# A change to a kernel

A Trainium2 kernel in raw Bass. Each change is traced through the code before it is run; then its result is given, and at the end why.

## The inputs

The reference program's inputs, by name, type and shape:

~~~text
x: float32 [12500, 96]
src: int32 [200000]
dst: int32 [200000]
edge_attr_17: float32 [200000, 17]
L0_gnn_W1: float32 [96, 17]
L0_gnn_b1: float32 [96]
L0_gnn_W2: float32 [96, 96]
L0_gnn_b2: float32 [96]
L0_gnn_Ws: float32 [96, 96]
L0_gnn_bs: float32 [96]
L0_gnn_Wn: float32 [96, 96]
L0_gnn_bn: float32 [96]
L1_gnn_Wp1: float32 [96, 96]
L1_gnn_bp1: float32 [96]
L1_gnn_Ws1: float32 [96, 96]
L1_gnn_Wn1: float32 [96, 96]
L1_gnn_b1: float32 [96]
L1_gnn_Wp2: float32 [96, 96]
L1_gnn_bp2: float32 [96]
L1_gnn_Ws2: float32 [96, 96]
L1_gnn_Wn2: float32 [96, 96]
L1_gnn_b2: float32 [96]
~~~

## The kernel

This version passes the check below. Parts that the changes do not touch are left out, as marked.

~~~python
from contextlib import ExitStack
import numpy as np
import concourse.bass as bass
from concourse import mybir
ALU = mybir.AluOpType
ACT = mybir.ActivationFunctionType
AX = mybir.AxisListType
F32 = mybir.dt.float32
BF16 = mybir.dt.bfloat16
I32 = mybir.dt.int32
F8 = mybir.dt.float8e4
P = 128
N, E, D, ED = 12500, 200000, 96, 17
T = -(-E // P)
EP = P * T
G = 28
# ... lines 17 to 19 left out
GQ = 4
# ... lines 21 to 24 left out
NBLK = -(-N // P)
# ... lines 26 to 29 left out
NC = len(SIZES)
# ... lines 31 to 36 left out
D1 = D + 1
# ... lines 38 to 51 left out
def build_by_partition(nc, memory, signals, src, dst, ea, x_rows, x_pm, xT, w1z, b1, w2a, wsa, wn, wpsa, out):
    def sb(name, shape, dt=F32):
        return memory.enter_context(nc.sbuf_tensor(name, shape, dt))
    def sem(name):
        signals.append(memory.enter_context(nc.semaphore(name)))
        return signals[-1]
# ... lines 58 to 69 left out
    dst_i = sb("dst_i", [P, T], I32)
# ... lines 71 to 79 left out
    hot_hi = sb("hot_hi", [P, G, NBLK], BF16)
# ... lines 81 to 84 left out
    b1_sb = sb("b1_sb", [D, 1])
    w2a_sb = sb("w2a_sb", [D1, D])
# ... lines 87 to 134 left out
    ps = [memory.enter_context(nc.psum_tensor(f"ps{i}", [P, 512], F32)) for i in range(8)]
# ... lines 136 to 149 left out
    ends_ready, rows_ready = sem("ends_ready"), sem("rows_ready")
# ... lines 151 to 171 left out
    def flat(ap):
        return ap.rearrange("p c d -> p (c d)")
# ... lines 174 to 197 left out
        for to, of in weights:
# ... lines 199 to 204 left out
        for ph in range(3):
# ... lines 206 to 272 left out
        for ph in range(3):
# ... lines 274 to 352 left out
        for ph in range(3):
# ... lines 354 to 418 left out
        for ph in range(3):
# ... lines 420 to 475 left out
        def chain(ins):
            done[0] += 1
            ins.then_inc(end_step, 1)
            dve.wait_ge(end_step, done[0])
# ... lines 480 to 514 left out
        for ph in range(3):
# ... lines 516 to 629 left out
BG = 14
BE = P * BG
BNB = -(-E // BE)
# ... lines 633 to 635 left out
K = 8
BT = BNB // K
assert BT * K == BNB
SLOTS = 4
B_NG = -(-BG // GQ)
B_TILE = 32
assert B_NG * B_TILE <= P and ED <= B_TILE
B_SIZES = [C] * BT
BNC = len(B_SIZES)
# ... lines 645 to 647 left out
U = 4
ND = K - U
NX = BT * ND
HALO = 48
# ... lines 652 to 667 stand in the diff
    return BGL if isinstance(b, int) and b == BNB - 1 else BG
# ... lines 669 to 680 left out
def build_by_batch(nc, ctx, bounds_f, bounds_i, bounds_ready, fits, regular, regular_ready, src, dst, nxt, prv, far, near,
                   ea, x_rows, x_pm, xT, w1r, b1, w2a, wsa, wn, wpsa, out):
    def sb(name, shape, dt=F32, memory=ctx):
        return memory.enter_context(nc.sbuf_tensor("b_" + name, shape, dt))
    def sem(name):
        return ctx.enter_context(nc.semaphore(name))
# ... lines 687 to 690 left out
    m_tab = [nc.dram_tensor(f"b_m_tab{i}", (NP, D), F32).ap() for i in range(2)]
    m_tab_v = [m.rearrange("(k p) d -> p k d", p=P) for m in m_tab]
# ... lines 693 to 706 stand in the diff
    starts = sb("starts", [P, BNB])
# ... lines 708 to 710 left out
    iota_i = sb("iota_i", [P, P], I32)
# ... lines 712 to 718 stand in the diff
    hot_head = sb("hot_head", [P, 2, P])
    pass_bc = sb("pass_bc", [P, 2, D])
    pass_row = sb("pass_row", [D, P])
    held = sb("held", [D, 2, P + 1])
    held_in = sb("held_in", [P, D])
# ... lines 724 to 734 stand in the diff
    bad = sb("bad", [1, 2])
# ... lines 736 to 754 left out
    wpsa_sb = sb("wpsa_sb", [D1, 2, 2 * D])
# ... lines 756 to 774 stand in the diff
        dup_n = sb("dup_n", [P, 1], F32, early)
        lone = sb("lone", [P, BG], F32, early)
# ... lines 777 to 783 stand in the diff
        place1 = sb("place1", [P, BG], F32, early)
        place_c = sb("place_c", [P, BG], F32, early)
# ... lines 786 to 794 stand in the diff
            prv_i = sb("prv_i", [P, BNB, BG], I32, setup)
            far_i = sb("far_i", [P, BNB, BG], I32, setup)
            is_end = sb("is_end", [P, BNB, BG], F32, setup)
            is_far = sb("is_far", [P, BNB, BG], F32, setup)
# ... lines 799 to 817 stand in the diff
    ps_t = ps[0:2]
    ps_o = [ps[2:4], ps[0:2], ps[0:2]]
# ... lines 820 to 826 left out
    turn_begun, load_begun, store_begun = sem("b_turn_begun"), sem("b_load_begun"), sem("b_store_begun")
# ... lines 828 to 831 left out
    rows_ready, rows_stored = sem("b_rows_ready"), sem("b_rows_stored")
# ... lines 833 to 839 left out
    m_stored, self_stored, new_stored, m3_stored = sem("b_m_stored"), sem("b_self_stored"), sem("b_new_stored"), sem("b_m3_stored")
    near_loaded = sem2("b_near_loaded")
# ... lines 842 to 848 stand in the diff
    hot_ready, pass_ready, keep_copied, step_done, extracted = (sem("b_hot_ready"), sem("b_pass_ready"), sem("b_keep_copied"),
                                                                sem("b_step_done"), sem("b_extracted"))
    last_T, scanned, held_T, held_copied = sem("b_last_T"), sem("b_scanned"), sem("b_held_T"), sem("b_held_copied")
# ... lines 852 to 858 stand in the diff
# ... lines 859 to 861 left out
    rows_copied, carry_made, start_made, carries_set = (sem("b_rows_copied"), sem("b_carry_made"), sem("b_start_made"),
                                                        sem("b_carries_set"))
    bad_ready, bad_found, flag_step = sem("b_bad_ready"), sem("b_bad_found"), sem("b_flag_step")
    def flat(ap):
        return ap.rearrange("p c d -> p (c d)")
    def is_int(v, at):
        return isinstance(v, int) and v == at
    def straight(body, tail, n):
        for J in range(BT):
            for k in range(n):
                body(J, k)
        tail()
    def turns(eng, body, tail, n=K):
        for k in range(n):
            body(0, k)
        with eng.Fori(1, BT - 1) as J:
            for k in range(n):
                body(J, k)
        for k in range(n):
            body(BT - 1, k)
        tail()
    def sync_program(sp):
# ... lines 884 to 890 left out
        for to, of in [(dst_i, dst), (nxt_i, nxt), (prv_i, prv), (far_i, far)]:
            sp.dma_start(flat(to[:, :, :]), of).then_inc(tables_loaded, 16)
        for to, of in [(w1r_sb[:, :], w1r), (b1_sb[:, :], b1), (w2a_sb[:, :], w2a),
                       (wn_sb[:, :, :], wn), (wpsa_sb[:, :, :], wpsa), (wsa_sb[:, :], wsa)]:
# ... lines 895 to 899 left out
        for ph in range(3):
# ... lines 901 to 906 left out
        for ph in range(3):
            base, node_base, turn = ph * BNB, ph * BNC, (ph - 1) * BT
# ... lines 909 to 934 left out
            def store_parts(j):
                sp.wait_ge(split_ready, j + (node_base + 1))
                sp.dma_start(m3_tab[ph][:, b_blocks(j, 1), :, :], m3_out[:, 0:b_size(j), :, :]).then_inc(m3_stored, 16)
            def load_near(d, s):
# ... lines 939 to 964 stand in the diff
                for g in range(B_NG):
                    sp.wait_ge(gathered0[s][g], b_gathers(J, k, b, g))
                    sp.sem_inc(load_begun, 1)
                ahead = k - (K - SLOTS) if last and k >= K - SLOTS else b + SLOTS
# ... lines 969 to 982 left out
                if k % 2 == 0:
                    if not (last and k == K - 2):
# ... lines 985 to 1003 stand in the diff
            def next_parts(i):
                sp.wait_ge(cell_ready, (BT - 1) * CELLS + (turn * CELLS + M3_PARTS[i + 1] // 2))
# ... lines 1006 to 1016 left out
            def body_max(J, u):
                last, later = is_int(J, BT - 1), not is_int(J, 0)
                more = not (last and ph == 2)
                ahead = 0 if last else J + 1
                if last and ph == 1 and u in (1, 3, U):
# ... lines 1022 to 1031 stand in the diff
                        sp.sem_inc(load_begun, 1)
                    sp.dma_start(src_idx[:, u, :], src[:, bass.ds(ahead * (K * BG) + u * BG, BG)]).then_inc(idx_loaded[u], 16)
                if u == 0 and later:
                    for i in range(ND):
# ... lines 1036 to 1042 stand in the diff
                    load_sums(J - 1)
# ... lines 1044 to 1051 left out
                        store_nodes(J - 1)
# ... lines 1053 to 1060 stand in the diff
                        sp.wait_ge(m3_stored, 16 * (node_base + BNC - 2) + 16)
# ... lines 1062 to 1065 left out
                sp.wait_ge(rows_stored, (base + BNB) * 16 + 32)
# ... lines 1067 to 1073 stand in the diff
                if ph < 2:
                    sp.wait_ge(self_stored, 16 * (node_base + BNC) + 16)
                    sp.wait_ge(m3_stored, 16 * (node_base + BNC) + 16)
                if ph == 1:
                    load_parts(ph, len(M3_PARTS) - 2)
                else:
# ... lines 1080 to 1093 stand in the diff
                turns(sp, body_sums, tail)
    def gpsimd_program(pool):
# ... lines 1096 to 1113 left out
        for ph in range(1, 3):
            turn = (ph - 1) * BT
            pool.wait_ge(m_stored, 16 * BNC * ph + 16)
            def body_max(J, u):
# ... lines 1118 to 1136 left out
    def tensor_program(pe):
# ... lines 1138 to 1144 left out
        for ph in range(3):
# ... lines 1146 to 1165 left out
            def nodes_used(j):
                pe.wait_ge(nodeT_copied, j + (node_base + 1))
                for c in range(b_size(j)):
                    at = c if ph == 0 else c % 4
# ... lines 1170 to 1205 left out
            def low_parts(d):
                pe.wait_ge(dup_ready, d + 1)
# ... lines 1208 to 1214 stand in the diff
                for t in range(BG):
# ... lines 1216 to 1258 left out
            def dense(J, u, part):
                unit = J * CELLS + turn * CELLS
                for cell in cells_of(u, part):
                    if cell == CELLS - 1:
                        pe.wait_ge(cell_done, unit + (cell - 1))
                    elif cell >= 4:
# ... lines 1265 to 1280 stand in the diff
                nc.tensor.matmul(ps_chain[0:D, ROW], pass_bc[:, q, :], ident[:, :], start=True, stop=True).then_inc(row_ready, 1)
# ... lines 1282 to 1314 left out
            def x_extract(F):
# ... lines 1316 to 1321 left out
                for i in range(ND):
                    for c in range(XT):
                        mm = nc.tensor.matmul(ps_agg[:, i * D:(i + 1) * D], hot[:, 1, i * XT + c, :], x_ring[:, i * XT + c, :],
                                              start=c == 0, stop=c == XT - 1)
# ... lines 1326 to 1338 stand in the diff
                b = J * K + u
                dense(J, u, 0)
# ... lines 1341 to 1371 left out
            def tail():
# ... lines 1373 to 1401 left out
    def scalar_program(act):
# ... lines 1403 to 1405 left out
        for ph in range(3):
# ... lines 1407 to 1458 left out
            def copy_rows(b, q):
                act.wait_ge(added_up, b + (1 + SLOTS))
                act.wait_ge(rows_stored, b * 16 + 16)
                nc.scalar.activation(rows_out[:, q, :], ps_sum[:, 0:D], ACT.Copy).then_inc(rows_ready, 1)
            def copy_low(d):
# ... lines 1464 to 1470 stand in the diff
                    act.wait_ge(x_stored, d * 48 - 48)
                nc.scalar.activation(comp_sb[:, s, :, :].rearrange("p v c -> p (v c)"), ps_low[:, 0:3 * XT], ACT.Copy
                                     ).then_inc(comp_copied, 1)
            def body_sums(J, k):
# ... lines 1475 to 1487 left out
                if k % 2:
# ... lines 1489 to 1494 stand in the diff
            def copy_heads(n):
                act.wait_ge(head_ready, n + 1)
                nc.scalar.activation(head_add[:, :], ps_chain[:, HEAD], ACT.Copy).then_inc(head_copied, 1)
# ... lines 1498 to 1500 left out
            def x_rows(F):
                for i in range(ND):
                    act.wait_ge(x_back, F * ND + (turn * ND + i + 1))
                    nc.scalar.activation(flat(x_ring[:, i * XT:(i + 1) * XT, :]), ps_x[i][:, 0:XT * D], ACT.Copy).then_inc(x_copied, 1)
                act.wait_ge(acc_turned, F + (turn + 1))
                act.wait_ge(rows_stored, F * (K * 16) + (base * 16 + 16 * U + 16))
# ... lines 1507 to 1524 stand in the diff
                    else:
                        nodes_turned(J - 1)
                        nodes_used(J - 1)
            def tail():
# ... lines 1529 to 1537 left out
            if ph == 0:
                for g in range(B_NG):
# ... lines 1540 to 1546 stand in the diff
        def chain(ins):
            done[0] += 1
            ins.then_inc(table_step, 1)
            dve.wait_ge(table_step, done[0])
# ... lines 1551 to 1556 stand in the diff
        v.memset(hot_carry_x[:, :, :], 0.0)
# ... lines 1558 to 1565 left out
        v.tensor_copy(ps_iota[:, 0:P], iota_i[:, :])
# ... lines 1567 to 1584 stand in the diff
        chain(v.tensor_tensor(cont_rel[:, :], rel[:, :, 0], keep[:, :, 0], ALU.mult))
# ... lines 1586 to 1593 left out
        def prep_linker(d, before):
            at = [before]
# ... lines 1596 to 1600 left out
        def find_doubles(d, b, s, uses):
# ... lines 1602 to 1615 stand in the diff
            link(v.tensor_tensor(same[:, :, :], key[:, HALO:].unsqueeze(2).to_broadcast([P, BG, HALO]), earlier,
# ... lines 1617 to 1619 left out
        def hots_of_nodes(d):
            link = prep_linker(d, 4)
            link(v.tensor_scalar(lone[:, :], dup[:, :], -1.0, 1.0, ALU.mult, ALU.add))
            link(v.scalar_tensor_tensor(low_v[:, :], lo_i[:, :], 1.0, lone[:, :], ALU.add, ALU.mult))
# ... lines 1624 to 1630 stand in the diff
            link = prep_linker(d, PREP_A)
# ... lines 1632 to 1647 left out
        def full_places(d, s):
# ... lines 1649 to 1665 stand in the diff
            def all_hots(b, q):
# ... lines 1667 to 1678 left out
            def linker(j, before):
                at = [before]
# ... lines 1681 to 1747 left out
            def splits(j):
                n, count = b_size(j), [0]
                def link(ins):
                    count[0] += 1
                    ins.then_inc(split_step, 1)
                    dve.wait_ge(split_step, j * 3 + (node_base * 3 + count[0]))
                dve.wait_ge(m_copied, j + (node_base + 1))
                dve.wait_ge(m3_stored, j * 16 + (node_base * 16 + 16))
                link(v.tensor_copy(m3_out[:, 0:n, 0, :], m_sb[:, 0:n, :]))
                link(v.tensor_tensor(t2[:, 0:n, :], m_sb[:, 0:n, :], m3_out[:, 0:n, 0, :], ALU.subtract))
                link(v.tensor_copy(m3_out[:, 0:n, 1, :], t2[:, 0:n, :]))
                v.tensor_tensor(m3_out[:, 0:n, 2, :], t2[:, 0:n, :], m3_out[:, 0:n, 1, :], ALU.subtract).then_inc(split_ready, 1)
            def body_sums(J, k):
# ... lines 1761 to 1778 left out
                    hots_of_nodes(d)
# ... lines 1780 to 1791 stand in the diff
                unit = J * CELLS + turn * CELLS
                for cell in cells_of(u, part):
                    of = ps_cell[cell_bank(cell)][0:D, :]
# ... lines 1795 to 1805 stand in the diff
# ... lines 1806 to 1811 left out
            def scan(J, n, u):
# ... lines 1813 to 1815 left out
                if u:
                    v.tensor_scalar(held[:, q, 0:1], held[:, 1 - q, P:P + 1], 0.0, None, ALU.add).then_inc(held_moved, 1)
                elif is_int(J, 0):
# ... lines 1819 to 1825 stand in the diff
                dve.wait_ge(scanned, n + 1)
# ... lines 1827 to 1842 left out
            def x_sum_up(F):
                dve.wait_ge(rows_copied, F + (turn + 1))
# ... lines 1845 to 1853 stand in the diff
                    dve.wait_ge(extracted, J * U + (turn * U + u))
# ... lines 1855 to 1869 left out
            def body_max(J, u):
# ... lines 1871 to 1891 left out
# ... lines 1892 to 1899 stand in the diff
                if u == 0 and later:
                    x_sum_up(J - 1)
# ... lines 1902 to 1907 stand in the diff
# ... lines 1908 to 1922 left out
# ... lines 1923 to 1930 stand in the diff
# ... lines 1931 to 1943 left out
            if ph == 0:
                turns(dve, body_sums, tail)
# ... lines 1946 to 1951 stand in the diff
        dve.wait_ge(bad_found, 1)
        v.tensor_scalar(bad[:, :], ps[0][0:1, 0:2], 0.0, None, ALU.is_equal).then_inc(flag_step, 1)
# ... lines 1954 to 1957 left out
def build(nc, arrays, out):
    with ExitStack() as ctx:
        def sem(name):
            return ctx.enter_context(nc.semaphore(name))
# ... lines 1962 to 2015 left out
            def chain(ins):
                done[0] += 1
                ins.then_inc(bound_step, 1)
                dve.wait_ge(bound_step, done[0])
# ... lines 2020 to 2056 left out
        full, last = np.split(x, [(BNB - 1) * BE])
        full = full.reshape((BNB - 1, P, BG) + x.shape[1:])
        last = last.reshape((1, P, BGL) + x.shape[1:])
        last = np.concatenate([last, np.repeat(last[:, :, -1:], BG - BGL, 2)], 2)
# ... lines 2061 to 2072 left out
        at, n = i // ND * K + U + i % ND, BG
# ... lines 2074 to 2094 left out
~~~

## The check

Each version is built for the chip and then run in the instruction-level simulator with its race detector on. The run must end, and the outputs must be finite and agree with the reference within bounds. A version can fail by a data race, a semaphore race, a deadlock, NaN or inf, wrong values, a read of memory that it has not written, or a refusal by the build. The simulator fills memory that was never written with NaN and refuses most reads of bytes that still belong to an earlier tile.

## Change 1, to the kernel above

~~~diff
--- before.py
+++ after.py
@@ -652,16 +652,25 @@
 XT = 3
 XS = XT * P
 CELLS = NBLK // 2
-CJ = 5
-CHUNKS = -(-NBLK // CJ)
-ABUF = 5
+CQ = 4
+CHUNKS = -(-CELLS // CQ)
+ABUF = 3
+LBUF = 2
 UNITS = U + 1
 M3_PARTS = [0, 2 * C, 6 * C, 10 * C, 12 * C, NBLK]
 CELL_PARTS = [3, 3, 2, 2]
-assert CHUNKS % ABUF == 0 and CHUNKS == UNITS * (CHUNKS // UNITS) and NBLK % 2 == 0
+assert NBLK % 2 == 0
 def cells_of(u, part):
     at = u * sum(CELL_PARTS) + sum(CELL_PARTS[:part])
     return range(at, min(at + CELL_PARTS[part], CELLS))
+def chunk_cells(g):
+    return range(g % CHUNKS * CQ, min((g % CHUNKS + 1) * CQ, CELLS))
+def cells_through(g):
+    return g // CHUNKS * CELLS + chunk_cells(g)[-1] + 1
+def unit_chunks(u):
+    return range(u * CHUNKS // UNITS, (u + 1) * CHUNKS // UNITS)
+def unit_chunks_done(u, part):
+    return [p for p in range(CHUNKS) if chunk_cells(p)[-1] in cells_of(u, part)]
 def cell_bank(cell):
     return 2 if cell == CELLS - 1 else cell % 4
 def b_steps(b):
@@ -693,14 +702,13 @@
     m3_tab = [nc.dram_tensor(f"b_m3_tab{i}", (P, NBLK, 3, D), BF16).ap() for i in range(2)]
     self_tab = [nc.dram_tensor(f"b_self_tab{i}", (P, NBLK * D), F32).ap() for i in range(2)]
     x1_tab = nc.dram_tensor("b_x1_tab", (P, NBLK * D), F32).ap()
-    low_tab = nc.dram_tensor("b_low_tab", (NX, NBLK * P), BF16).ap()
-    a_tab = nc.dram_tensor("b_a_tab", (NX, P, NBLK * P), BF16).ap()
+    low_tab = nc.dram_tensor("b_low_tab", (NX, CELLS * P), BF16).ap()
     xidx_tab = nc.dram_tensor("b_xidx_tab", (P, NX * XT), I32).ap()
-    xrelq_tab = nc.dram_tensor("b_xrelq_tab", (P, NX * XT), F32).ap()
-    xrel_tab = nc.dram_tensor("b_xrel_tab", (NX, XS + 2), F32).ap()
+    xrelq_tab = nc.dram_tensor("b_xrelq_tab", (P, NX * XT), BF16).ap()
+    xrel_tab = nc.dram_tensor("b_xrel_tab", (NX, XS + 2), BF16).ap()
     src_idx = sb("src_idx", [P, SLOTS, BG], I32)
     ring = sb("ring", [P, SLOTS, BG, D])
-    end_rel = sb("end_rel", [P, BNB, BG])
+    end_rel = sb("end_rel", [P, BNB, BG], BF16)
     keep = sb("keep", [P, BNB, BG])
     head_rel = sb("head_rel", [P, BNB])
     passes = sb("passes", [P, BNB])
@@ -712,7 +720,9 @@
     iota1 = sb("iota1", [P, P])
     row_i = sb("row_i", [P, 1], I32)
     row_f = sb("row_f", [P, 1])
-    low_row = sb("low_row", [P, 1])
+    far_row = sb("far_row", [P, 1])
+    minus_low = sb("minus_low", [P, 1])
+    one_col = sb("one_col", [P, 1])
     hot = sb("hot", [P, 2, BG, P])
     hot_carry = sb("hot_carry", [P, 2, P])
     hot_carry_x = sb("hot_carry_x", [P, ND, P])
@@ -724,11 +734,7 @@
     head_add = sb("head_add", [P, D])
     rows_out = sb("rows_out", [P, 2, D])
     rows_x = sb("rows_x", [P, ND, D])
-    w1r_sb = sb("w1r_sb", [B_NG * B_TILE, D])
-    b1_sb = sb("b1_sb", [D, 1])
-    w2a_sb = sb("w2a_sb", [D1, D])
     ident = sb("ident", [P, P])
-    before = sb("before", [P, P])
     ones = sb("ones", [P, P])
     far_any = sb("far_any", [P, 2])
     most = sb("most", [P, 1])
@@ -756,19 +762,22 @@
     eps_col = sb("eps_col", [P, 1])
     zero_col = sb("zero_col", [P, 1])
     zero_rows = sb("zero_rows", [P, D])
-    edge_cols = sb("edge_cols", [NX, 2])
+    edge_cols = sb("edge_cols", [NX, 2], BF16)
     with ExitStack() as early:
         rel = sb("rel", [P, BNB, BG], F32, early)
+        w1r_sb = sb("w1r_sb", [B_NG * B_TILE, D], F32, early)
+        b1_sb = sb("b1_sb", [D, 1], F32, early)
+        w2a_sb = sb("w2a_sb", [D1, D], F32, early)
+        before = sb("before", [P, P], F32, early)
         ea_sb = sb("ea_sb", [B_NG * B_TILE, 2, GQ * P], F32, early)
         hT = sb("hT", [D1, B_NG, GQ * P], F32, early)
         xT_sb = sb("xT_sb", [D + 2, C * P], F32, early)
         near_sb = sb("near_sb", [P, 2, 2, HALO + BG], I32, early)
         hi8_i = sb("hi8_i", [P, HALO + BG], I32, early)
         key = sb("key", [P, HALO + BG], F32, early)
-        iota_b = sb("iota_b", [P, NBLK], BF16, early)
-        hi7_i = sb("hi7_i", [P, BG], I32, early)
+        iota_b = sb("iota_b", [P, CELLS], BF16, early)
         lo_i = sb("lo_i", [P, BG], I32, early)
-        hi7_p = sb("hi7_p", [P, BG], F32, early)
+        hi_p = sb("hi_p", [P, BG], F32, early)
         rel_p = sb("rel_p", [P, BG], F32, early)
         same = sb("same", [P, BG, HALO], BF16, early)
         dup = sb("dup", [P, BG], F32, early)
@@ -777,7 +786,7 @@
         low_v = sb("low_v", [P, BG], F32, early)
         vals = sb("vals", [P, BG, 3], BF16, early)
         hot_n = sb("hot_n", [P, BG, P], BF16, early)
-        hot_hi = sb("hot_hi", [P, BG, NBLK], BF16, early)
+        hot_hi = sb("hot_hi", [P, BG, CELLS], BF16, early)
         prefix = sb("prefix", [P, 1], F32, early)
         ones_g = sb("ones_g", [P, BG], F32, early)
         place = sb("place", [P, BG], F32, early)
@@ -786,9 +795,10 @@
         place_q = sb("place_q", [P, BG], F32, early)
         hot_q = sb("hot_q", [P, BG, P], BF16, early)
         vals_c = sb("vals_c", [P, BG, 3, XT], BF16, early)
-        low_sb = sb("low_sb", [NBLK, P], BF16, early)
+        low_sb = sb("low_sb", [CELLS, P], BF16, early)
         comp_sb = sb("comp_sb", [P, 2, 3, XT], F32, early)
         xidx_new = sb("xidx_new", [P, 2, XT], I32, early)
+        xrel_new = sb("xrel_new", [P, 2, XT], BF16, early)
         with ExitStack() as setup:
             dst_i = sb("dst_i", [P, BNB, BG], I32, setup)
             nxt_i = sb("nxt_i", [P, BNB, BG], I32, setup)
@@ -799,19 +809,19 @@
             head_ends = sb("head_ends", [P, BNB], F32, setup)
             cont_rel = sb("cont_rel", [P, BNB], F32, setup)
             whole = sb("whole", [P, BNB], F32, setup)
-        low_bc = sb("low_bc", [P, NBLK * P], BF16, early)
-        a_new = sb("a_new", [P, NBLK * P], BF16, early)
-    m3_sb = sb("m3_sb", [P, NBLK, 3, D], BF16)
-    a_sb = sb("a_sb", [P, ABUF, ND, CJ * P], BF16)
+            dst_p = sb("dst_p", [P, BNB, BG], F32, setup)
+    a_sb = sb("a_sb", [P, ABUF, 2, ND, CQ * P], BF16)
+    low_in = sb("low_in", [P, LBUF, ND, CQ * P], BF16)
     acc = sb("acc", [D, ND * P])
     acc_end = sb("acc_end", [D, ND * P])
     x_idx = sb("x_idx", [P, ND * XT], I32)
     x_ring = sb("x_ring", [P, ND * XT, D])
     x_run = sb("x_run", [D, ND, XS])
-    x_rows_in = sb("x_rows_in", [D, ND, XS + 1])
+    x_rows_in = sb("x_rows_in", [D, ND, XS + 1], BF16)
     x_keep = sb("x_keep", [D, ND, XS], BF16)
-    x_rel = sb("x_rel", [P, 2, ND * XT])
+    x_rel = sb("x_rel", [P, 2, ND * XT], BF16)
     x_end = sb("x_end", [P, ND * XT])
+    m3_sb = sb("m3_sb", [P, NBLK, 3, D], BF16)
     ps = [ctx.enter_context(nc.psum_tensor(f"b_ps{i}", [P, 512], F32)) for i in range(8)]
     ps_h, ps_w, ps_prefix, ps_low, ps_sum, ps_iota = ps[0:4], ps[4:6], ps[2], ps[3], ps[6], ps[7]
     ps_cell, ps_chain, ps_agg, ps_x = [ps[2], ps[3], ps[6], ps[7]], ps[4], ps[5], [ps[0], ps[1], ps[4], ps[5]]
@@ -842,7 +852,8 @@
     prep_step, dup_ready, hots_ready = sem("b_prep_step"), sem("b_dup_ready"), sem("b_hots_ready")
     prefix_ready, prefix_read, low_ready, low_copied = (sem("b_prefix_ready"), sem("b_prefix_read"), sem("b_low_ready"),
                                                         sem("b_low_copied"))
-    low_stored, low_loaded, a_made, a_stored = sem("b_low_stored"), sem("b_low_loaded"), sem("b_a_made"), sem("b_a_stored")
+    low_stored, low_loaded = sem("b_low_stored"), [sem(f"b_low_loaded{i}") for i in range(LBUF)]
+    distance_ready, near_made, far_made = sem("b_distance_ready"), sem("b_near_made"), sem("b_far_made")
     places_ready, comp_ready, comp_copied, xidx_ready, x_stored = (sem("b_places_ready"), sem("b_comp_ready"), sem("b_comp_copied"),
                                                                    sem("b_xidx_ready"), sem("b_x_stored"))
     edges_stored, place_split = sem("b_edges_stored"), sem("b_place_split")
@@ -852,7 +863,7 @@
     held_moved = sem("b_held_moved")
     row_ready, row_copied = sem("b_row_ready"), sem("b_row_copied")
     head_ready, head_copied = sem("b_head_ready"), sem("b_head_copied")
-    m3_loaded, a_loaded = [sem(f"b_m3_loaded{i}") for i in range(len(M3_PARTS) - 1)], [sem(f"b_a_loaded{i}") for i in range(ABUF)]
+    m3_loaded = [sem(f"b_m3_loaded{i}") for i in range(len(M3_PARTS) - 1)]
     cell_ready, cell_done, acc_ended, acc_turned = sem("b_cell_ready"), sem("b_cell_done"), sem("b_acc_ended"), sem("b_acc_turned")
     xidx_loaded, xrow_loaded, xrel_loaded, x_gathered = (sem("b_xidx_loaded"), sem("b_xrow_loaded"), sem("b_xrel_loaded"),
                                                          sem("b_x_gathered"))
@@ -939,26 +950,16 @@
                 sp.dma_start(near_sb[:, s, :, :], near[:, bass.ds(d, 1), :, :].rearrange("p a t e -> p (a t) e")
                              ).then_inc(near_loaded[s], 16)
             def store_places(d, s):
-                sp.wait_ge(comp_copied, d + 1)
                 sp.wait_ge(xidx_ready, d + 1)
                 sp.sem_inc(store_begun, 1)
                 sp.dma_start(xidx_tab[:, bass.ds(d * XT, XT)], xidx_new[:, s, :]).then_inc(x_stored, 16)
-                sp.dma_start(xrelq_tab[:, bass.ds(d * XT, XT)], comp_sb[:, s, 2, :]).then_inc(x_stored, 16)
-                sp.dma_start(xrel_tab[bass.ds(d, 1), 1:1 + XS].rearrange("a (c q) -> q (a c)", c=XT), comp_sb[:, s, 2, :], allow_slow_non_contiguous=True
+                sp.dma_start(xrelq_tab[:, bass.ds(d * XT, XT)], xrel_new[:, s, :]).then_inc(x_stored, 16)
+                sp.dma_start(xrel_tab[bass.ds(d, 1), 1:1 + XS].rearrange("a (c q) -> q (a c)", c=XT), xrel_new[:, s, :], allow_slow_non_contiguous=True
                              ).then_inc(x_stored, 16)
-            def store_masks(d):
-                sp.wait_ge(a_made, d + 1)
-                sp.sem_inc(store_begun, 1)
-                sp.dma_start(a_tab[bass.ds(d, 1), :, :].rearrange("a p n -> (a p) n"), a_new[:, :]).then_inc(a_stored, 16)
             def store_low(d):
                 sp.wait_ge(low_copied, d + 1)
                 sp.sem_inc(store_begun, 1)
                 sp.dma_start(low_tab[bass.ds(d, 1), :].rearrange("a (j n) -> (a j) n", n=P), low_sb[:, :]).then_inc(low_stored, 16)
-            def spread_low(d):
-                if not is_int(d, 0):
-                    sp.wait_ge(a_made, d)
-                sp.wait_ge(low_stored, d * 16 + 16)
-                sp.dma_start(low_bc[:, :], low_tab[bass.ds(d, 1), :].to_broadcast([P, NBLK * P])).then_inc(low_loaded, 16)
             def body_sums(J, k):
                 b, s, d = J * K + k, k % SLOTS, J * ND + k // 2
                 last = is_int(J, BT - 1)
@@ -985,19 +986,22 @@
                         if not is_int(d, 0):
                             sp.wait_ge(hots_ready, d)
                         load_near(d + 1, (k // 2 + 1) % 2)
-                    if not (is_int(d, 0) or is_int(d, 1)):
-                        store_masks(d - 2)
-                    if not is_int(d, 0):
-                        spread_low(d - 1)
                 else:
                     if not is_int(d, 0):
                         store_places(d - 1, (k // 2 - 1) % 2)
                     store_low(d)
-            def load_chunk(J, c):
-                n = min(CJ, NBLK - c * CJ)
-                sp.dma_start(a_sb[:, c % ABUF, :, 0:n * P],
-                             a_tab[bass.ds(J * ND, ND), :, c * CJ * P:(c * CJ + n) * P].rearrange("s p n -> p s n")
-                             ).then_inc(a_loaded[c % ABUF], 16)
+                if last and k in (1, 3, 5):
+                    if k == 1:
+                        sp.wait_ge(m3_stored, 16 * (BNC - 2) + 16)
+                    for i in ((0, 1), (2,), (3,))[k // 2]:
+                        load_parts(0, i)
+            def load_low(g):
+                if g >= LBUF:
+                    sp.wait_ge(near_made, g - LBUF + 1)
+                    sp.wait_ge(far_made, g - LBUF + 1)
+                J, n, at = g // CHUNKS % BT, len(chunk_cells(g)) * P, chunk_cells(g)[0] * P
+                sp.dma_start(low_in[:, g % LBUF, :, 0:n],
+                             low_tab[J * ND:(J + 1) * ND, at:at + n].unsqueeze(0).to_broadcast([P, ND, n])).then_inc(low_loaded[g % LBUF], 16)
             def load_parts(of, i):
                 j0, j1 = M3_PARTS[i:i + 2]
                 sp.dma_start(m3_sb[:, j0:j1, :, :], m3_tab[of][:, j0:j1, :, :]).then_inc(m3_loaded[i], 16)
@@ -1022,10 +1026,10 @@
                     if u == 1:
                         sp.wait_ge(m3_stored, 16 * (node_base + BNC - 3) + 16)
                     next_parts([1, 3, U].index(u))
-                for c in range(u * (CHUNKS // UNITS), (u + 1) * (CHUNKS // UNITS)):
-                    if c + ABUF < CHUNKS or more:
-                        sp.wait_ge(cell_ready, J * CELLS + (turn * CELLS + (min(c * CJ + CJ, NBLK) - 1) // 2 + 1))
-                        load_chunk(J if c + ABUF < CHUNKS else ahead, (c + ABUF) % CHUNKS)
+                for p in unit_chunks(u):
+                    g = (J + turn) * CHUNKS + p + ABUF + LBUF
+                    if g < 2 * BT * CHUNKS:
+                        load_low(g)
                 if u < U and more:
                     for g in range(B_NG):
                         sp.wait_ge(gathered1[u][g], J * (16 * len(b_tiles(None, g))) + 16 * len(b_tiles(None, g)) * (turn + 1))
@@ -1036,7 +1040,7 @@
                         store_rows(J * K + (i - ND), rows_x[:, i, :])
                 if u > 0:
                     store_rows(J * K + (u - 1), rows_out[:, (u - 1) % 2, :])
-                if u == 1 and ph == 1 and not (is_int(J, 0) or is_int(J, 1)):
+                if u == 2 and ph == 1 and not (is_int(J, 0) or is_int(J, 1)):
                     store_parts(J - 2)
                 if u == 2 and later:
                     load_nodes(J - 1)
@@ -1053,8 +1057,6 @@
             def tail():
                 load_nodes(BNC - 1)
                 if ph == 0:
-                    store_masks(NX - 2)
-                    spread_low(NX - 1)
                     store_rows(BNB - 1, rows_out[:, 1, :])
                 else:
                     if ph == 1:
@@ -1067,7 +1069,6 @@
                 load_sums(BNC - 1)
                 if ph == 0:
                     store_places(NX - 1, (NX - 1) % 2)
-                    store_masks(NX - 1)
                 store_nodes(BNC - 1)
                 if ph < 2:
                     store_parts(BNC - 1)
@@ -1080,14 +1081,14 @@
                     sp.wait_ge(new_stored, 16 * BNC * (1 if ph == 0 else 2) + 16)
             if ph == 1:
                 sp.wait_ge(x_stored, 48 * NX)
-                sp.wait_ge(a_stored, 16 * NX)
+                sp.wait_ge(low_stored, 16 * NX)
+                load_low(0)
+                load_parts(0, len(M3_PARTS) - 2)
+                load_low(1)
                 load_places(0)
-                load_chunk(0, 0)
-                for i in range(len(M3_PARTS) - 1):
-                    load_parts(0, i)
-                    if i + 1 < ABUF:
-                        load_chunk(0, i + 1)
                 load_runs(0)
+                for g in range(LBUF, ABUF + LBUF):
+                    load_low(g)
             if ph:
                 straight(body_max, tail, UNITS)
             else:
@@ -1208,7 +1209,7 @@
                 nc.tensor.matmul(ps_prefix[:, 0:1], before[:, :], dup_n[:, :], start=True, stop=True).then_inc(prefix_ready, 1)
                 pe.wait_ge(hots_ready, d + 1)
                 for t in range(BG):
-                    mm = nc.tensor.matmul(ps_low[0:NBLK, 0:P], hot_hi[:, t, :], hot_n[:, t, :], start=t == 0, stop=t == BG - 1)
+                    mm = nc.tensor.matmul(ps_low[0:CELLS, 0:P], hot_hi[:, t, :], hot_n[:, t, :], start=t == 0, stop=t == BG - 1)
                 mm.then_inc(low_ready, 1)
             def pack_places(d):
                 pe.wait_ge(places_ready, d + 1)
@@ -1265,16 +1266,18 @@
                         pe.wait_ge(cell_done, unit + (cell - 3))
                     elif cell == 2 and not (is_int(J, 0) and ph == 1):
                         pe.wait_ge(cell_done, unit)
-                    for j in (2 * cell, 2 * cell + 1):
-                        c = j // CJ
-                        if j % CJ == 0:
-                            pe.wait_ge(a_loaded[c % ABUF], J * (16 * CHUNKS // ABUF) + 16 * (turn * CHUNKS // ABUF + c // ABUF + 1))
+                    g, at = (J + turn) * CHUNKS + cell // CQ, cell % CQ * P
+                    if cell % CQ == 0:
+                        pe.wait_ge(near_made, g + 1)
+                        pe.wait_ge(far_made, g + 1)
+                    for h in range(2):
+                        j = 2 * cell + h
                         if j in M3_PARTS and is_int(J, 0):
                             pe.wait_ge(m3_loaded[M3_PARTS.index(j)], 16 * ph)
                         for part3 in range(3):
                             mm = nc.tensor.matmul(ps_cell[cell_bank(cell)][0:D, :].rearrange("p (s n) -> p s n", s=ND),
-                                                  m3_sb[:, j, part3, :], a_sb[:, c % ABUF, :, (j % CJ) * P:(j % CJ + 1) * P],
-                                                  start=j % 2 == 0 and part3 == 0, stop=j % 2 == 1 and part3 == 2)
+                                                  m3_sb[:, j, part3, :], a_sb[:, g % ABUF, h, :, at:at + P],
+                                                  start=h == 0 and part3 == 0, stop=h == 1 and part3 == 2)
                     mm.then_inc(cell_ready, 1)
             def row(n, q):
                 pe.wait_ge(pass_ready, n + 1)
@@ -1326,13 +1329,12 @@
                 mm.then_inc(x_extracted, 1)
             def x_carry(F, whole):
                 pe.wait_ge(carries_set, F + (turn + 1))
-                for i in range(1, ND):
-                    pe.wait_ge(rows_ready, F * K + (base + U + i + 1))
-                    nc.tensor.matmul(ps[i % 2][:, 0:D], hot_carry_x[:, i - 1, :], rows_x[:, i - 1, :], start=True, stop=True
-                                     ).then_inc(carry_made, 1)
+                pe.wait_ge(rows_ready, F * K + (base + U + 2))
+                for i in range(ND - 1):
+                    mm = nc.tensor.matmul(ps[0][:, i * D:(i + 1) * D], hot_carry_x[:, i, :], rows_x[:, i, :], start=True, stop=True)
+                mm.then_inc(carry_made, 1)
                 if whole:
-                    pe.wait_ge(rows_ready, F * K + (base + K + 1))
-                    nc.tensor.matmul(ps[0][0:D, 0:1], rows_x[:, ND - 1, :], hot_carry_x[:, ND - 1, 0:1], start=True, stop=True
+                    nc.tensor.matmul(ps[1][0:D, 0:1], rows_x[:, ND - 1, :], hot_carry_x[:, ND - 1, 0:1], start=True, stop=True
                                      ).then_inc(start_made, 1)
             def body_max(J, u):
                 later, n = not is_int(J, 0), J * U + turn * U + u
@@ -1464,7 +1466,7 @@
                 act.wait_ge(low_ready, d + 1)
                 if not is_int(d, 0):
                     act.wait_ge(low_stored, d * 16)
-                nc.scalar.activation(low_sb[:, :], ps_low[0:NBLK, 0:P], ACT.Copy).then_inc(low_copied, 1)
+                nc.scalar.activation(low_sb[:, :], ps_low[0:CELLS, 0:P], ACT.Copy).then_inc(low_copied, 1)
             def copy_places(d, s):
                 act.wait_ge(comp_ready, d + 1)
                 if not (is_int(d, 0) or is_int(d, 1)):
@@ -1489,6 +1491,20 @@
                     copy_places(d, k // 2 % 2)
                 else:
                     copy_low(d)
+            def near_mask(g):
+                n = len(chunk_cells(g)) * P
+                to = a_sb[:, g % ABUF, 0, :, 0:n]
+                act.wait_ge(low_loaded[g % LBUF], 16 * (g // LBUF + 1))
+                if g >= ABUF:
+                    act.wait_ge(cell_ready, cells_through(g - ABUF))
+                nc.scalar.activation(to, low_in[:, g % LBUF, :, 0:n], ACT.Abs, bias=minus_low[:, 0:1]).then_inc(distance_ready, 1)
+                act.wait_ge(distance_ready, g + 1)
+                nc.scalar.activation(to, to, ACT.Relu, bias=one_col[:, 0:1], scale=-1.0).then_inc(near_made, 1)
+            def near_masks(J, u, part):
+                for p in unit_chunks_done(u, part):
+                    g = (J + turn) * CHUNKS + p + ABUF
+                    if g < 2 * BT * CHUNKS:
+                        near_mask(g)
             def copy_held(n):
                 act.wait_ge(held_T, n + 1)
                 nc.scalar.activation(held_in[:, :], ps_chain[:, HELD], ACT.Copy).then_inc(held_copied, 1)
@@ -1507,18 +1523,22 @@
                 nc.scalar.activation(flat(rows_x[:, :, :]), ps_chain[:, 0:ND * D], ACT.Copy).then_inc(rows_copied, 1)
             def body_max(J, u):
                 later, n = not is_int(J, 0), J * U + turn * U + u
+                near_masks(J, u, 0)
                 if u:
                     copy_held(n - 1)
                 elif later:
                     x_rows(J - 1)
                 if u == U - 1 and later:
                     sums_turned(J - 1)
+                near_masks(J, u, 1)
                 if u == U and later:
                     first_root(J - 1)
                 if u:
                     copy_heads(n - 1)
+                near_masks(J, u, 2)
                 if u < U:
                     copy_row(n)
+                near_masks(J, u, 3)
                 if u == U and later:
                     if ph == 2:
                         second_root(J - 1)
@@ -1540,7 +1560,10 @@
                     relu(0, g)
                 turns(act, body_sums, tail)
             else:
-                turns(act, body_max, tail, UNITS)
+                if ph == 1:
+                    for g in range(ABUF):
+                        near_mask(g)
+                straight(body_max, tail, UNITS)
     def vector_program(dve):
         v = nc.vector
         done = [0]
@@ -1551,6 +1574,7 @@
         v.memset(zero_rows[:, :], 0.0)
         v.memset(eps_col[:, :], LN_EPS)
         v.memset(zero_col[:, :], 0.0)
+        v.memset(one_col[:, :], 1.0)
         v.memset(nodeT[D:D1, :], 1.0)
         v.memset(xT_sb[D:D + 2, :], 1.0)
         v.memset(hot_carry[:, :, :], 0.0)
@@ -1567,18 +1591,19 @@
         v.tensor_copy(row_f[:, :], row_i[:, :])
         v.tensor_copy(starts[:, :], ps_sum[:, 0:BNB])
         chain(v.tensor_tensor(keep[:, :, :], dst_i[:, :, :], prv_i[:, :, :], ALU.is_equal))
-        v.tensor_scalar(low_row[:, :], row_f[:, :], 1.0, None, ALU.add)
-        v.tensor_copy(iota_b[:, :], iota1[:, 0:NBLK])
+        v.tensor_scalar(far_row[:, :], row_f[:, :], float(P + 1), None, ALU.add)
+        v.tensor_scalar(minus_low[:, :], row_f[:, :], -1.0, -1.0, ALU.mult, ALU.add)
+        v.tensor_copy(iota_b[:, :], iota1[:, 0:CELLS])
         v.tensor_tensor(is_far[:, :, :], dst_i[:, :, :], far_i[:, :, :], ALU.is_equal)
         v.tensor_tensor(is_end[:, :, :], dst_i[:, :, :], nxt_i[:, :, :], ALU.not_equal)
         v.tensor_tensor(head_ends[:, :], dst_i[:, :, 0], nxt_i[:, :, BG - 1], ALU.not_equal)
         v.tensor_tensor(whole[:, :], dst_i[:, :, 0], dst_i[:, :, BG - 1], ALU.is_equal)
-        v.tensor_scalar(end_rel[:, :, :], dst_i[:, :, :], 1.0, None, ALU.add)
+        v.tensor_scalar(dst_p[:, :, :], dst_i[:, :, :], 1.0, None, ALU.add)
         dve.wait_ge(spread, 2)
         chain(v.tensor_copy(goes_on[:, :], ps_w[0][:, 0:BNB]))
         v.tensor_tensor(carry_at[:, 1:BNB], starts[:, 1:BNB], starts[:, 0:BNB - 1], ALU.subtract)
         v.tensor_reduce(far_any[:, 1:2], flat(is_far[:, :, :]), AX.X, ALU.max)
-        chain(v.tensor_tensor(rel[:, :, :], end_rel[:, :, :], starts[:, :].unsqueeze(2).to_broadcast([P, BNB, BG]),
+        chain(v.tensor_tensor(rel[:, :, :], dst_p[:, :, :], starts[:, :].unsqueeze(2).to_broadcast([P, BNB, BG]),
                               ALU.subtract))
         v.tensor_tensor(passes[:, :], whole[:, :], keep[:, :, 0], ALU.mult)
         v.tensor_tensor(end_rel[:, :, :], rel[:, :, :], is_end[:, :, :], ALU.mult)
@@ -1602,14 +1627,13 @@
             link = prep_linker(d, 0)
             near_dst, near_src = near_sb[:, s, 0, :], near_sb[:, s, 1, :]
             dve.wait_ge(near_loaded[s], uses)
-            v.tensor_scalar(hi7_i[:, :], near_src[:, HALO:], 7, None, ALU.logical_shift_right)
-            v.tensor_scalar(lo_i[:, :], near_src[:, HALO:], P - 1, None, ALU.bitwise_and)
+            v.tensor_scalar(lo_i[:, :], near_src[:, HALO:], 2 * P - 1, None, ALU.bitwise_and)
             v.tensor_scalar(rel_p[:, :], near_dst[:, HALO:], starts[:, bass.ds(b, 1)], 1.0, ALU.subtract, ALU.add)
             link(v.tensor_scalar(hi8_i[:, :], near_src, 8, None, ALU.logical_shift_right))
-            v.tensor_copy(vals[:, :, 0], hi7_i[:, :])
+            v.tensor_copy(vals[:, :, 0], hi8_i[:, HALO:])
             v.tensor_copy(vals[:, :, 1], lo_i[:, :])
             v.tensor_copy(vals[:, :, 2], rel_p[:, :])
-            v.tensor_scalar(hi7_p[:, :], hi7_i[:, :], 1.0, None, ALU.add)
+            v.tensor_scalar(hi_p[:, :], hi8_i[:, HALO:], 1.0, None, ALU.add)
             link(v.scalar_tensor_tensor(key[:, :], near_dst, 64.0, hi8_i[:, :], ALU.mult, ALU.add))
             keys = key[:, :]
             earlier = bass.AP(keys.tensor, keys.offset, [list(keys.ap[0]), [1, BG], [1, HALO]])
@@ -1624,7 +1648,7 @@
             one_hots(hot_n[:, :, :], rel_p[:, :], ps_iota)
         def hots_of_blocks():
             for t in range(BG):
-                last = v.tensor_scalar(hot_hi[:, t, :], iota_b[:, :], hi7_p[:, t:t + 1], low_v[:, t:t + 1],
+                last = v.tensor_scalar(hot_hi[:, t, :], iota_b[:, :], hi_p[:, t:t + 1], low_v[:, t:t + 1],
                                        ALU.is_equal, ALU.mult)
             last.then_inc(hots_ready, 1)
         def place_doubles(d):
@@ -1649,17 +1673,16 @@
             dve.wait_ge(comp_copied, d + 1)
             if not (is_int(d, 0) or is_int(d, 1)):
                 dve.wait_ge(x_stored, d * 48 - 48)
-            v.scalar_tensor_tensor(xidx_new[:, s, :], comp_sb[:, s, 0, :], float(P), comp_sb[:, s, 1, :], ALU.mult, ALU.add
+            v.tensor_copy(xrel_new[:, s, :], comp_sb[:, s, 2, :])
+            v.scalar_tensor_tensor(xidx_new[:, s, :], comp_sb[:, s, 0, :], float(2 * P), comp_sb[:, s, 1, :], ALU.mult, ALU.add
                                    ).then_inc(xidx_ready, 1)
-        def mask(d, h):
-            half = slice(h * CELLS * P, (h + 1) * CELLS * P)
-            if h == 0:
-                dve.wait_ge(low_loaded, d * 16 + 16)
-                if not is_int(d, 0):
-                    dve.wait_ge(a_stored, d * 16)
-            last = v.tensor_scalar(a_new[:, half], low_bc[:, half], low_row[:, 0:1], None, ALU.is_equal)
-            if h == 1:
-                last.then_inc(a_made, 1)
+        def far_mask(g):
+            n = len(chunk_cells(g)) * P
+            dve.wait_ge(low_loaded[g % LBUF], 16 * (g // LBUF + 1))
+            if g >= ABUF:
+                dve.wait_ge(cell_ready, cells_through(g - ABUF))
+            v.tensor_scalar(a_sb[:, g % ABUF, 1, :, 0:n], low_in[:, g % LBUF, :, 0:n], far_row[:, 0:1], None, ALU.is_equal
+                            ).then_inc(far_made, 1)
         for ph in range(3):
             base, node_base, turn = ph * BNB, ph * BNC, (ph - 1) * BT
             per = BG - 1
@@ -1780,12 +1803,8 @@
                 message(J, k, b, 2)
                 if k % 2 == 0:
                     hots_of_blocks()
-                elif not is_int(d, 0):
-                    mask(d - 1, 0)
                 if b_groups(b) == B_NG:
                     message(J, k, b, 3)
-                if k % 2 and not is_int(d, 0):
-                    mask(d - 1, 1)
                 if later and k == K_STORE:
                     splits(J - 1)
             def cells(J, u, part):
@@ -1795,11 +1814,14 @@
                     dve.wait_ge(cell_ready, unit + (cell + 1))
                     if cell == 0:
                         v.tensor_copy(acc[:, :], of).then_inc(cell_done, 1)
-                        continue
-                    dve.wait_ge(cell_done, unit + cell)
-                    if cell == CELLS - 1 and not (is_int(J, 0) and ph == 1):
-                        dve.wait_ge(acc_turned, J + turn)
-                    v.tensor_tensor(acc_end[:, :] if cell == CELLS - 1 else acc[:, :], of, acc[:, :], ALU.max).then_inc(cell_done, 1)
+                    else:
+                        dve.wait_ge(cell_done, unit + cell)
+                        if cell == CELLS - 1 and not (is_int(J, 0) and ph == 1):
+                            dve.wait_ge(acc_turned, J + turn)
+                        v.tensor_tensor(acc_end[:, :] if cell == CELLS - 1 else acc[:, :], of, acc[:, :], ALU.max).then_inc(cell_done, 1)
+                    g = (J + turn) * CHUNKS + cell // CQ + ABUF
+                    if cell == chunk_cells(g - ABUF)[-1] and g < 2 * BT * CHUNKS:
+                        far_mask(g)
             def steps(J, u, n, g):
                 tiles = b_tiles(None, g)
                 dve.wait_ge(gathered1[u][g], J * (16 * len(tiles)) + 16 * len(tiles) * (turn + 1))
@@ -1819,7 +1841,7 @@
                     v.memset(held[:, q, 0:1], 0.0).then_inc(held_moved, 1)
                 else:
                     dve.wait_ge(start_made, J + (ph - 1) * (BT - 1))
-                    v.tensor_copy(held[:, q, 0:1], ps[0][0:D, 0:1]).then_inc(held_moved, 1)
+                    v.tensor_copy(held[:, q, 0:1], ps[1][0:D, 0:1]).then_inc(held_moved, 1)
                 dve.wait_ge(held_moved, n + 1)
                 v.tensor_tensor_scan(held[:, q, 1:P + 1], pass_row[:, :], ps_chain[0:D, LAST], held[:, q, 0:1],
                                      ALU.mult, ALU.max).then_inc(scanned, 1)
@@ -1845,9 +1867,9 @@
                 dve.wait_ge(x_extracted, F + (turn + 1))
                 v.tensor_tensor(flat(rows_x[:, :, :]), ps_agg[:, 0:ND * D], flat(rows_x[:, :, :]), ALU.max).then_inc(rows_ready, 1)
             def x_carry(F):
-                for i in range(1, ND):
-                    dve.wait_ge(carry_made, F * (ND - 1) + (turn * (ND - 1) + i))
-                    v.tensor_tensor(rows_x[:, i, :], ps[i % 2][:, 0:D], rows_x[:, i, :], ALU.max).then_inc(rows_ready, 1)
+                dve.wait_ge(carry_made, F + (turn + 1))
+                v.tensor_tensor(flat(rows_x[:, 1:ND, :]), ps[0][:, 0:(ND - 1) * D], flat(rows_x[:, 1:ND, :]), ALU.max
+                                ).then_inc(rows_ready, ND - 1)
             def end_hots(J, u, b, half):
                 tiles = slice(0, BG // 2) if half == 0 else slice(BG // 2, BG)
                 if half == 0 and not (is_int(J, 0) and ph == 1 and u == 0):
@@ -1892,8 +1914,6 @@
                 if u < U:
                     steps(J, u, n, 1)
                     end_hots(J, u, b, 0)
-                    if u == 0 and ph == 1 and J > 1:
-                        splits(J - 2)
                 else:
                     x_keeps(J)
                 cells(J, u, 2)
@@ -1902,6 +1922,8 @@
                 if u < U:
                     steps(J, u, n, 2)
                     end_hots(J, u, b, 1)
+                    if u == 1 and ph == 1 and J > 1:
+                        splits(J - 2)
                 else:
                     if later:
                         node_second(J - 1)
@@ -1923,8 +1945,6 @@
             def tail():
                 if ph == 0:
                     full_places(NX - 1, (NX - 1) % 2)
-                    mask(NX - 1, 0)
-                    mask(NX - 1, 1)
                     node_first(BNC - 1)
                     node_second(BNC - 1)
                     splits(BNC - 1)
@@ -1946,6 +1966,8 @@
             else:
                 if ph == 1:
                     dve.wait_ge(added_up, BNB + SLOTS)
+                    for g in range(ABUF):
+                        far_mask(g)
                 straight(body_max, tail, UNITS)
         v.tensor_scalar(far_any[:, 0:1], most[:, :], float(XS), None, ALU.is_gt).then_inc(bad_ready, 1)
         v.tensor_reduce(regular_f[:, :], fits[:, :], AX.X, ALU.min).then_inc(flag_step, 1)
~~~

### Trace

1. Hunks in order.
- Constants: `CJ` gives way to `CQ=4`. CELLS=49, so CHUNKS=13 (12 of four cells, one of one). ABUF=3, LBUF=2, with chunk helpers.
- Tables: `a_tab` goes; `low_tab` becomes 49*128 wide; `xrelq_tab`, `xrel_tab`, `end_rel`, `edge_cols`, `x_rows_in`, `x_rel` become BF16.
- SBUF: `far_row`, `minus_low`, `one_col`, `xrel_new`, `dst_p`, `low_in` are new. Three weights and `before` move into `early`. `a_sb` is reshaped and `m3_sb` goes last.
- Semaphores: `distance_ready`, `near_made`, `far_made` and two `low_loaded` arrive; `a_made`, `a_stored`, `a_loaded` go.
- Sync: masks are no longer stored, `load_low` replaces `load_chunk`, and parts 0 to 3 load in phase 0. `store_parts(J - 2)` moves to u=2.
- PE: dense reads half h of `a_sb`; `x_carry` writes three column ranges of ps[0], then the start into ps[1].
- ACT: `near_mask`, and the turns are unrolled. DVE: 256-wide lows, `far_mask`, `x_carry` in one instruction, `splits(J - 2)` at u=1.

2. Values. `lo_i` is 0..255, so a non-duplicate gives `low_v` 1..256, exact in bf16. For row p, near is relu(1 - |low - (p+1)|), which is 1 only at low = p+1. `far_row` = p+129 matches lows 129..256. `hi_p` is `hi8_i + 1`, and the index is rebuilt with `float(2 * P)`. Low 0 gives 0 at p=0 in both masks. The encoding agrees with `j = 2 * cell + h`.

3. Does the early load of `m3_sb` strike live `early` bytes? Before it in the same space lie a_sb 24576, low_in 8192, acc and acc_end 4096, x_idx 48, x_ring 4608, x_run 6144, x_rows_in 3080, x_keep 3072, x_rel and x_end 96: 53912 bytes. `early` without setup sums to about 36222 (rel 6272, hT 8192, ea_sb 4096, xT_sb 3584, hot_n and hot_q 7168, and small ones). The setup tensors do reach past 53912, but they are consumed before the phase 0 loops, while the load follows `sp.wait_ge(m3_stored, 16 * (BNC - 2) + 16)`, a count that DVE's later splits feed. No overlap of live bytes.

4. Space at the end: the late region grows by roughly 4040 bytes, and the persistent part shrinks by about 4400 (`end_rel` 3136, the three weights and `before` 1284). No growth worth summing.

5. Are the stored parts available? Part 3 ends at block 12C = 84, which needs stores 0 to 11. The wait is 208 = 16*12+16, consistent with the extra 16 used throughout. PE's `16 * ph` at phase 1 is 16 on each part, one load apiece, part 4 included.

6. Do `load_low` and the masks deadlock? Loads 0 and 1 need no mask; load 2 waits for near and far mask 0, load 4 for mask 2. The prologues make masks 0 to 2, which those loads satisfy. At u=0, p=0 gives g=5, waiting for near and far count 4, that is mask 3, after chunk 0 (cells 0-3). Cells 0-9 run in u=0, and p=1 asks for mask 4, after cell 7. At u=4, cells 40-48 finish chunks 10, 11, 12, the very range of `unit_chunks(4)`. Each sync wait is thus met inside its own unit, like the old cell waits; g stops at 364 on all three engines.

7. Reuse of `a_sb`: `near_mask(g)` and `far_mask(g)` wait for `cell_ready` at `cells_through(g - ABUF)`, the last matmul of the old chunk. PE waits for both masks at `cell % CQ == 0`. The ACT in-place second step waits on `distance_ready`. `low_in` reuse waits for both readers, with one semaphore per slot. These handshakes are complete.

8. Phase 1 overwrites former `early` bytes. Sync's tail waits for all `m3_stored`, then `x_stored` and `low_stored`, before any `load_low`. The masks follow `low_loaded`, and the final `x_stored` implies `pack_places(NX - 1)` on PE. Matmuls complete in order by the Trainium skill's tensor engine page, so earlier readers of `hT` are finished. Some tail lines are left out; nothing printed contradicts this.

9. `splits(J - 2)` at u=1 and the store at u=2 on the last turn: the u=1 wait asks for `node_base + BNC - 3` stores, through index 10, issued at J=12. The moved store of index 11 comes after without being needed by that wait.

10. `x_carry`. PE waits for `rows_ready` at U+2, issues three matmuls from rows_x[0], [1], [2], and puts `mm.then_inc(carry_made, 1)` on the third. It then issues, when `whole`, `nc.tensor.matmul(ps[1][0:D, 0:1], rows_x[:, ND - 1, :], ...).then_inc(start_made, 1)`. The old wait `rows_ready, F * K + (base + K + 1)` before the start matmul is gone.
DVE waits only `carry_made, F + (turn + 1)` and then writes `rows_x[:, 1:ND, :]`, which includes rows_x[ND-1].

11. Does anything hold that write until the start matmul has read rows_x[3]? `carry_made` fires at the third carry matmul, one instruction too early. `start_made` is awaited only in `scan`. In the old code start_made depended on DVE's own carry, so `x_carry` had to precede that scan; the calls in the DVE body are unchanged but left out. A `cell_ready` wait between them could in principle order it, if PE issues the start before that cell. Inside `x_carry` itself no such wait is printed, and the wait that PE needs for `carry_made` does not cover the following matmul.

12. Counts still add up: 1 from `x_sum_up`, `ND - 1` from the carry, U from the batches, K per turn. Taking carries from unmerged rows changes values only if one node fills a whole batch of 1792 edges, unlikely here. The start now also lives in ps[1] until `scan` copies it, a longer hold on that bank than before; its next users are left out.

13. Weighing: encodings, space and the mask handshakes hold. The remaining fault is DVE's in-place maximum over rows_x[ND-1] against PE's start matmul, unordered by the printed semaphores, first met on turn J=1 of phase 1. A data race is the forecast, with a left-out intervening wait as the main way it could be closed.

Verdict before the run: it fails with a data race (chance of passing: 32 in 100).

### Result

The version failed with a data race.

~~~text
RaceCondition: Single-core race (core 0)
WRITE(b_rows_x) without proper synchronization with prior op READ(b_rows_x) which is PE instruction #6270, but this WRITE is only synchronized with PE instructions through #6269.
Prior Instruction I-15228 :  PE Matmult out=[dt.float32@b_ps1_set:[[512, 96], [1, 1]]] in=[dt.float32@b_hot_carry_x_set+384:[[512, 128], [1, 1]], dt.float32@b_rows_x_set+288:[[384, 128], [1, 96]]] start_tensor_calc=True stop_tensor_calc=True tile_size=(128, 128) tile_position=(0, 0)  update:S[b_start_made]++1
Current Instruction I-38274 : DVE TensorTensor out=[dt.float32@b_rows_x_set+96:[[384, 128], [1, 288]]] in=[dt.float32@b_ps0_set:[[512, 128], [1, 288]], dt.float32@b_rows_x_set+96:[[384, 128], [1, 288]]] op=AluOpType.max  update:S[b_rows_ready]+=3
  Fil
~~~

## Trying a fix

Steps 10, 11 and 13 found it: PE #6270 is the start matmul reading `b_rows_x_set+288`, DVE's write is synchronised only through #6269, the `carry_made` matmul. Issuing the start matmul before the carries puts its read under that increment and keeps the single DVE maximum.

~~~diff
--- before.py
+++ after.py
@@ -1331,10 +1331,10 @@
                 pe.wait_ge(carries_set, F + (turn + 1))
                 pe.wait_ge(rows_ready, F * K + (base + U + 2))
+                if whole:
+                    nc.tensor.matmul(ps[1][0:D, 0:1], rows_x[:, ND - 1, :], hot_carry_x[:, ND - 1, 0:1], start=True, stop=True
+                                     ).then_inc(start_made, 1)
                 for i in range(ND - 1):
                     mm = nc.tensor.matmul(ps[0][:, i * D:(i + 1) * D], hot_carry_x[:, i, :], rows_x[:, i, :], start=True, stop=True)
                 mm.then_inc(carry_made, 1)
-                if whole:
-                    nc.tensor.matmul(ps[1][0:D, 0:1], rows_x[:, ND - 1, :], hot_carry_x[:, ND - 1, 0:1], start=True, stop=True
-                                     ).then_inc(start_made, 1)
             def body_max(J, u):
                 later, n = not is_int(J, 0), J * U + turn * U + u
~~~

Matmuls complete in program order, so `carry_made` on the last carry now also covers the start matmul's read of `rows_x[:, ND - 1, :]`. No count changes, no wait is added, and the start still follows `carries_set` and `rows_ready`, so no new deadlock arises. The remaining risk is a fault in later turns or phase 2 that this one hid, such as the longer hold on `ps[1]`, whose next users are left out. A pass is likelier than not. Chance of passing: 77 in 100.

The patched version passed the check.

The run confirms that moving the start matmul ahead of the carries closes the race: the patch cures the fault. It fixes the read of `rows_x[:, ND - 1, :]` before the maximum, where the code before change 1 read it after; a selected row that the carry alters would enter the start unmerged. The pass does not prove the longer hold on `ps[1]` or the other hunks alone, and the patched version was not run on a chip.

## Why change 1 failed

The deciding rule comes from the code and the message: an increment covers its own matmul and earlier ones, not a later one. Before the change the start matmul waited on `rows_ready` at `base + K + 1`, after DVE's last carry write.

On a chip the engines run in parallel and the order is equally missing. Whether a value would change was not run: it does so only if the selected row is one that the carry alters.

The trace in hindsight. The forecast was right; steps 10 and 11 decided it. Recounted: 53912 and 36222 bytes hold on the printed shapes, the second with `C` = 7, whose line is left out; 208, 13 chunks and 364 hold. Step 13's "first met on turn J=1 of phase 1" rests on call sites left out; the message names no turn. Step 11's intervening `cell_ready` wait was open for the same reason; the result settles that none orders this pair. The wait on `carry_made` that step 11 ascribes to PE is DVE's. The pass of the patched version shows that the check accepts the mask handshakes, the early part loads, the space and the carries from unmerged rows of step 12 together; no run tested them one by one.

To carry over. When several operations are merged into one wider write, list every reader of the widened range and check that each is ordered against the write: for a reader on another engine, as here, either the reader waits for the write, or the writer waits for an increment placed on that reader or on a later instruction that cannot complete before it.
